# A change to a kernel

A Trainium2 kernel in raw Bass. Each change is traced through the code before it is run; then its result is given, and at the end why.

## The inputs

From the reference program:

~~~python
kernel_name = 'mk_xattn_seq_d1_seqx_r8_1d617c'
~~~

The reference program's inputs, by name, type and shape:

~~~text
x: float32 [64, 64, 256]
ctx_2048: float32 [64, 64, 256]
L0_xattn_ln1_w: float32 [256]
L0_xattn_ln1_b: float32 [256]
L0_xattn_ln2_w: float32 [256]
L0_xattn_ln2_b: float32 [256]
L0_xattn_maa_x: float32 [256]
L0_xattn_maa_w1: float32 [256, 160]
L0_xattn_maa_w2: float32 [5, 32, 256]
L0_xattn_maa_stack: float32 [5, 256]
L0_xattn_time_decay: float32 [256]
L0_xattn_decay_w1: float32 [256, 64]
L0_xattn_decay_w2: float32 [64, 256]
L0_xattn_faaaa: float32 [32, 8]
L0_xattn_Wr: float32 [256, 256]
L0_xattn_Wk: float32 [256, 256]
L0_xattn_Wv: float32 [256, 256]
L0_xattn_Wg: float32 [256, 256]
L0_xattn_Wo: float32 [256, 256]
L0_xattn_gn_w: float32 [256]
L0_xattn_gn_b: float32 [256]
L0_xattn_ffn_maa_k: float32 [256]
L0_xattn_ffn_maa_r: float32 [256]
L0_xattn_ffn_Wk: float32 [256, 256]
L0_xattn_ffn_Wr: float32 [256, 256]
L0_xattn_ffn_Wv: float32 [256, 256]
~~~

## The kernel

This version passes the check below. Parts that the changes do not touch are left out, as marked.

~~~python
from contextlib import ExitStack
import concourse.bass as bass
from concourse import mybir
F32 = mybir.dt.float32
ALU = mybir.AluOpType
ACT = mybir.ActivationFunctionType
B, L, E, H = 64, 64, 256, 32
S = E // H
LORA, DECAY = 32, 64
EPS = 1e-5
P = 128
FOLD, DFOLD = P // LORA, P // DECAY
HF = E // P
SEQS = [4, 6, 8, 8, 8, 8, 8, 8, 6]
FIRST = [sum(SEQS[:c]) for c in range(len(SEQS))]
NCH = len(SEQS)
NB = 8
T = NB * L
TT = T // P
assert sum(SEQS) == B and all(2 <= n <= NB and n * L % P == 0 for n in SEQS)
G4 = P // H
JH = S // G4
NQ = JH * HF
DVE_ORDER = [("rk", 2), ("out", 4), ("sc0", 2), ("cen", 3), ("bonus", 2), ("rs0", 2), ("shift", 1), ("a1", 2),
             ("gate", 3), ("sc1", 2), ("mix0", 1), ("res", 3), ("mix1", 1), ("a2", 2), ("mix2", 1), ("rs1", 2),
             ("sc2", 2), ("mix3", 1), ("rs2", 2), ("shift2", 3), ("a3", 2), ("mix4", 1), ("sc3", 2),
             ("rs3", 2), ("a0", 1), ("att", 2)]
PE_ORDER = [("M", 3), ("CB", 2), ("T1", 1), ("VR", 3), ("S0", 2), ("W1", 1), ("X0", 1), ("WO", 3), ("X1", 1),
            ("P0", 1), ("X2", 1), ("P1", 1), ("X3", 1), ("S1", 2), ("D1", 1), ("T2", 3), ("X4", 1), ("P3", 1),
            ("RR", 3), ("S2", 2), ("KK", 3), ("D2", 1), ("S3", 2), ("Y2", 3), ("P4", 1)]
ACT_ORDER = [("w", 2), ("tg", 2), ("sq", 3), ("xn", 1), ("rstd", 3), ("th", 1), ("st", 0), ("v", 1),
             ("st2", 3), ("k", 1), ("nrm2", 3), ("xn2", 3), ("thd", 1), ("nrm", 0), ("rr", 3), ("kk", 3),
             ("r", 1)]
POOL_ORDER = [("prev1", 1), ("s01", 2), ("rd1", 0), ("s02", 2), ("rd2", 3), ("s03", 2), ("s00", 1),
              ("prev2", 2)]
SP_ORDER = [("lx", 0), ("so", 4), ("lr", 3), ("vst", 1), ("vl0", 1), ("vl1", 1)]
LAGS = 4
VECS = ["ln1_w", "ln1_b", "ln2_w", "ln2_b", "maa_x", "maa0", "maa1", "maa2", "maa3", "maa4",
        "time_decay", "u", "gn_w", "gn_b", "ffn_k", "ffn_r"]
COL = {name: HF * n for n, name in enumerate(VECS)}
MIX_K, MIX_W, MIX_V, MIX_R, MIX_G = range(5)
MIXES = [MIX_V, MIX_K, MIX_W, MIX_R, MIX_G]
LARGE = ["Wv", "Wk", "Wr", "Wg", "Wo", "Fr", "Fk", "Fv"]
def extent(c):
    return SEQS[c], SEQS[c] * L, SEQS[c] * L // P
def build(nc, x, prev, s0, vecs, w1, w2, dw1, dw2, large, consts, out):
    vscr = nc.dram_tensor("v_scratch", [2, E * T], F32, kind="Internal").ap()
    with ExitStack() as ctx:
        def sb(name, shape):
            return ctx.enter_context(nc.sbuf_tensor(name, shape, F32))
        def sem(name):
            return ctx.enter_context(nc.semaphore(name))
        prev_sb = sb("prev_sb", [P, 2, HF, B])
        s0_sb = sb("s0_sb", [P, HF, S, B])
        vec_sb = sb("vec_sb", [P, HF * len(VECS)])
        w1_sb = sb("w1_sb", [P, HF, 5 * LORA])
        w2_sb = sb("w2_sb", [P, 4 + FOLD, E])
        dw1_sb = sb("dw1_sb", [P, HF, DECAY])
        dw2_sb = sb("dw2_sb", [P, DFOLD, E])
        large_sb = sb("large_sb", [P, len(LARGE), HF, E])
        const_sb = sb("const_sb", [P, 2 * P + HF * P + HF * H])
        eps_sb = sb("eps_sb", [P, 1])
        neg_half = sb("neg_half", [P, TT])
        ident = const_sb[:, 0:P]
        head_mean = const_sb[:, P:2 * P]
        sum_k_wide = const_sb[:, 2 * P:2 * P + HF * P].rearrange("p (a m) -> p a m", a=HF)
        sum_k = const_sb[:, 2 * P + HF * P:].rearrange("p (a m) -> p a m", a=HF)
        x_tok = sb("x_tok", [P, 2, TT, E])
# ... lines 69 to 71 left out
        sh1 = sb("sh1", [P, TT])
        xhat = sb("xhat", [P, TT, E])
        xnp = sb("xnp", [P, HF, NB, L + 1])
        sx = sb("sx", [P, HF, T])
        mix = sb("mix", [P, HF, T])
        th = sb("th", [P, 2, T])
        x5 = sb("x5", [P, 3, HF, T])
        v_sb = sb("v_sb", [P, JH, T])
        k_sb = sb("k_sb", [P, 2, HF, T])
        r_sb = sb("r_sb", [P, 2, HF, T])
        w_sb = sb("w_sb", [P, 2, HF, NB, L])
        thd = sb("thd", [P, T // DFOLD])
        sg = sb("sg", [P, 2, JH, T])
        bonus = sb("bonus", [P, 2, JH, T])
        vrep = sb("vrep", [P, HF, S * T])
        kv = sb("kv", [P, 2, G4, NB, L])
        att = sb("att", [P, JH, T])
        sq = sb("sq", [P, JH, T])
# ... lines 90 to 93 left out
        rs2 = sb("rs2", [P, TT])
# ... lines 95 to 99 left out
        ob = sb("ob", [P, TT, E])
        pa = ctx.enter_context(nc.psum_tensor("pa", [P, 2, T], F32))
        pb = ctx.enter_context(nc.psum_tensor("pb", [P, 2, T], F32))
        pc = ctx.enter_context(nc.psum_tensor("pc", [P, 2, T], F32))
        patt = ctx.enter_context(nc.psum_tensor("patt", [P, JH, T], F32))
        pc_tok = pc[:, :, :].rearrange("p a (t e) -> p (a t) e", e=E)
        in_const, in_vec, in_prev, in_w1, in_w2, in_dw, in_s0 = [
            sem(n) for n in ("in_const", "in_vec", "in_prev", "in_w1", "in_w2", "in_dw", "in_s0")]
        in_vk, in_rg, in_late = [sem(n) for n in ("in_vk", "in_rg", "in_late")]
        LARGE_PARTS = [(["Wv", "Wk"], in_vk), (["Wr", "Wg"], in_rg), (["Wo", "Fv"], in_late)]
# ... lines 110 to 112 left out
        begun1, powered1, scale1_ready, begun2, powered2, scale2_ready = [sem(n) for n in ("begun1", "powered1", "scale1_ready", "begun2", "powered2", "scale2_ready")]
        mean1_ready, var1_ready, xhat_ready, sx_ready, mix_ready = [sem(n) for n in ("mean1_ready", "var1_ready", "xhat_ready", "sx_ready", "mix_ready")]
        mixed, x5_ready, rk_ready, bonus_ready, sg_ready = [sem(n) for n in ("mixed", "x5_ready", "rk_ready", "bonus_ready", "sg_ready")]
        kv_ready, state_ready, rs_ready = [sem(n) for n in ("kv_ready", "state_ready", "rs_ready")]
        att_ready, cen_ready, scaled, y_ready, x2_ready = [sem(n) for n in ("att_ready", "cen_ready", "scaled", "y_ready", "x2_ready")]
        mean2_ready, var2_ready, xhat2_ready, sx2_ready, xk_ready, xr_ready = [sem(n) for n in ("mean2_ready", "var2_ready", "xhat2_ready", "sx2_ready", "xk_ready", "xr_ready")]
        gated, out_ready = sem("gated"), sem("out_ready")
        xn_ready, th_ready, v_ready, k_ready, thd_ready, r_ready = [sem(n) for n in ("xn_ready", "th_ready", "v_ready", "k_ready", "thd_ready", "r_ready")]
        e_ready, w_ready, sq_ready, ln_ready, rstd_ready = [sem(n) for n in ("e_ready", "w_ready", "sq_ready", "ln_ready", "rstd_ready")]
        xn2_ready, trr_ready, relu_ready, kk_ready = [sem(n) for n in ("xn2_ready", "trr_ready", "relu_ready", "kk_ready")]
        t1_done, w1_done, x_done, pv_done, pk_done, d1_done, pr_done, d2_done, pg_done, cb_done = [
            sem(n) for n in ("t1_done", "w1_done", "x_done", "pv_done", "pk_done", "d1_done", "pr_done", "d2_done", "pg_done", "cb_done")]
        summed, mean_done, var_done, wo_done, t2_done, rr_done, kk_done, y2_done = [
            sem(n) for n in ("summed", "mean_done", "var_done", "wo_done", "t2_done", "rr_done", "kk_done", "y2_done")]
        e_buf = sb("e_buf", [P, HF, T])
        rk, kk_buf, xhat2, sx2 = th, sq, ob, sq
        def vec(name, half):
            return vec_sb[:, COL[name] + half:COL[name] + half + 1]
        def weight(name, kt):
            return large_sb[:, LARGE.index(name), kt, :]
        def by_seq(ap):
            return ap.rearrange("p (b t) -> p b t", t=L)
        v_in_half = [v_in, sem("v_in1")]
        def x5_slot(n):
            return n % 3
        def summed_mixes(c, n):
            return 4 * c + (n + 1 if n < 2 else n)
        block = ctx.enter_context(nc.Block())
        @block.sync
        def _(sp):
            def tokens(dram, c):
                n = extent(c)[1]
                return dram[FIRST[c] * L:FIRST[c] * L + n, :].rearrange("(t p) e -> p t e", p=P)
            def scratch(c, p):
                n = extent(c)[1]
                return vscr[p, 0:E * n].rearrange("(h d t) -> h d t", h=H, d=S)
            def load_x(c, p):
                if c >= 2:
                    sp.wait_ge(xhat_ready, c - 1)
                sp.dma_start(x_tok[:, p, 0:extent(c)[2]], tokens(x, c)).then_inc(x_in[p], 16)
            def load_large(names, done):
                lo, hi = LARGE.index(names[0]), LARGE.index(names[-1]) + 1
                sp.dma_start(large_sb[:, lo:hi, :, :], large[:, lo:hi]).then_inc(done, 16)
            def load_next(c, p):
                if c >= 2:
                    load_x(c, p)
            def store_v(c, p):
                sp.wait_ge(v_ready, c + 1)
                for j in range(JH):
                    sp.dma_start(scratch(c, p)[:, G4 * j:G4 * (j + 1), :].rearrange("h d t -> d h t"),
                                 v_sb[:, j, 0:extent(c)[1]]).then_inc(v_stored, 16)
            def load_v(c, p, half):
                if half == 0:
                    sp.wait_ge(v_stored, 16 * JH * (c + 1))
                if c >= 1:
                    sp.wait_ge(kv_ready, NQ * (c - 1) + (NQ - 1 if half == 0 else NQ))
                heads = H // HF
                n = extent(c)[1]
                src = scratch(c, p).rearrange("h d t -> h (d t)")[half * heads:(half + 1) * heads]
                src = src.unsqueeze(1).broadcast_to([heads, S, S * n])
                sp.dma_start(vrep[:, half, 0:S * n], src).then_inc(v_in_half[half], 16)
            def load_res(c, p):
                if c >= 1:
                    sp.wait_ge(out_ready, c)
                sp.dma_start(xres[:, 0:extent(c)[2], :], tokens(x, c)).then_inc(res_in, 16)
            def store_out(c, p):
                sp.wait_ge(out_ready, c + 1)
                sp.dma_start(tokens(out, c), ob[:, 0:extent(c)[2], :]).then_inc(out_stored, 16)
            load_x(0, 0)
            sp.dma_start(const_sb[:, :], consts).then_inc(in_const, 16)
            sp.dma_start(vec_sb[:, :], vecs).then_inc(in_vec, 16)
            sp.dma_start(prev_sb[:, :, :, :], prev).then_inc(in_prev, 16)
            sp.dma_start(w1_sb[:, :, :], w1).then_inc(in_w1, 16)
            sp.dma_start(w2_sb[:, :, :], w2).then_inc(in_w2, 16)
            for names, done in LARGE_PARTS[0:2]:
                load_large(names, done)
            sp.dma_start(dw1_sb[:, :, :], dw1).then_inc(in_dw, 16)
            sp.dma_start(dw2_sb[:, :, :], dw2).then_inc(in_dw, 16)
            load_x(1, 1)
            sp.dma_start(s0_sb[:, :, :, :], s0).then_inc(in_s0, 16)
            for names, done in LARGE_PARTS[2:]:
                load_large(names, done)
            stages = {
                "lx": load_next, "vst": store_v, "vl0": lambda c, p: load_v(c, p, 0), "vl1": lambda c, p: load_v(c, p, 1),
                "lr": load_res, "so": store_out}
            for i in range(NCH + LAGS):
                for name, lag in SP_ORDER:
                    if 0 <= i - lag < NCH:
                        stages[name](i - lag, (i - lag) % 2)
            sp.wait_ge(out_stored, 16 * NCH)
            sp.wait_ge(v_stored, 16 * JH * NCH)
        @block.gpsimd
        def _(pool):
# ... lines 206 to 208 left out
            pool.wait_ge(inited, 3)
            def put_prev(c, dst, row, done):
                if c == 0:
                    pool.wait_ge(in_prev, 16)
                nb = extent(c)[0]
                pool.tensor_copy(dst[:, :, 0:nb, 0], prev_sb[:, row, :, FIRST[c]:FIRST[c] + nb]).then_inc(done, 1)
            def token_scale(c, mean, var, rs, sh, begun, powered, done, var_ready, used):
                pool.wait_ge(var_ready, c + 1)
# ... lines 217 to 225 left out
            def put_s0(c, q):
                j, half = divmod(q, HF)
                if c > 0 or q >= 2:
                    pool.wait_ge(summed, NQ * c + q - 1)
                if c == 0 and q == 0:
                    pool.wait_ge(in_s0, 16)
                nb = extent(c)[0]
                pool.tensor_copy(kv[:, q % 2, :, 0:nb, 0],
                                 s0_sb[:, half, G4 * j:G4 * (j + 1), FIRST[c]:FIRST[c] + nb]).then_inc(s0_put, 1)
            def a_prev(c):
                if c >= 1:
                    pool.wait_ge(x5_ready, 4 * c)
                    pool.wait_ge(d1_done, c)
                put_prev(c, xnp, 1, prev1_put)
            def c_prev(c):
                if c >= 1:
                    pool.wait_ge(xk_ready, c)
                put_prev(c, xn2p, 0, prev2_put)
# ... lines 244 to 253 left out
        def _(dve):
            def a_shift(c, p):
                dve.wait_ge(xn_ready, c + 1)
                nb, n = extent(c)[0:2]
                dve.wait_ge(prev1_put, c + 1)
                dve.tensor_tensor(sx[:, :, 0:n].rearrange("p a (b t) -> p a b t", t=L),
                                  xnp[:, :, 0:nb, 0:L], xnp[:, :, 0:nb, 1:L + 1], ALU.subtract).then_inc(sx_ready, 1)
                dve.wait_ge(sx_ready, c + 1)
                if c >= 1:
                    dve.wait_ge(w1_done, c)
                for a in range(HF):
                    ins = dve.scalar_tensor_tensor(out=by_seq(mix[:, a, 0:n]), in0=by_seq(sx[:, a, 0:n]), scalar=vec("maa_x", a),
                                                   in1=xnp[:, a, 0:nb, 1:L + 1], op0=ALU.mult, op1=ALU.add)
                ins.then_inc(mix_ready, 1)
            def a_mix(c, p, n):
                g = MIXES[n]
                nb, nt = extent(c)[0:2]
                src = pa if n == 0 else pb
                dve.wait_ge(x_done, 5 * c + n + 1)
                if n >= 3:
                    dve.wait_ge([pv_done, pk_done][n - 3], c + 1)
                elif c >= 1:
                    dve.wait_ge([pr_done, pg_done, d1_done][n], c)
                slot = x5_slot(n)
                for a in range(HF):
                    ins = dve.scalar_tensor_tensor(out=x5[:, slot, a, 0:nt], in0=src[:, a, 0:nt], scalar=vec(f"maa{g}", a),
                                                   in1=sx[:, a, 0:nt], op0=ALU.add, op1=ALU.mult)
                ins.then_inc(mixed, 1)
                if g == MIX_W:
                    return
                dve.wait_ge(mixed, 5 * c + n + 1)
                dst = x5[:, slot, :, 0:nt].rearrange("p a (b t) -> p a b t", t=L)
                dve.tensor_tensor(dst, dst, xnp[:, :, 0:nb, 1:L + 1], ALU.add).then_inc(x5_ready, 1)
            def a_rk(c, p):
                dve.wait_ge(r_ready, c + 1)
                dve.wait_ge(k_ready, c + 1)
                dve.wait_ge(x_done, 5 * (c + 1))
                n = extent(c)[1]
                for a in range(HF):
                    ins = dve.scalar_tensor_tensor(out=rk[:, a, 0:n], in0=r_sb[:, p, a, 0:n], scalar=vec("u", a),
                                                   in1=k_sb[:, p, a, 0:n], op0=ALU.mult, op1=ALU.mult)
                ins.then_inc(rk_ready, 1)
            def a_bonus(c, p):
                dve.wait_ge(cb_done, c + 1)
                if c >= 2:
                    dve.wait_ge(att_ready, c - 1)
                n = extent(c)[1]
                dve.tensor_tensor(bonus[:, p, :, 0:n], v_sb[:, :, 0:n], pb[:, 0:1, 0:n].broadcast_to([P, JH, n]), ALU.mult).then_inc(bonus_ready, 1)
            def b_products(c, p, q):
                j, half = divmod(q, HF)
                dve.wait_ge(k_ready, c + 1)
                dve.wait_ge(v_in_half[half], 16 * (c + 1))
                if c > 0 or q >= 2:
                    dve.wait_ge(summed, NQ * c + q - 1)
                nb, n = extent(c)[0:2]
                kk = by_seq(k_sb[:, p, half, 0:n])[:, :, 0:L - 1]
                vv = vrep[:, half, 0:S * n].rearrange("p (d b t) -> p d b t", d=S, t=L)
                for d in range(G4):
                    ins = dve.tensor_tensor(kv[:, q % 2, d, 0:nb, 1:L], vv[:, G4 * j + d, :, 0:L - 1], kk, ALU.mult)
                ins.then_inc(kv_ready, 1)
            def b_scan(c, p, q):
                dve.wait_ge(kv_ready, NQ * c + q + 1)
                dve.wait_ge(s0_put, NQ * c + q + 1)
                dve.wait_ge(w_ready, c + 1)
                nb = extent(c)[0]
                for d in range(G4):
                    flat = kv[:, q % 2, d, 0:nb].rearrange("p b t -> p (b t)")
                    ins = dve.tensor_tensor_scan(flat, w_sb[:, p, q % HF, 0:nb].rearrange("p b t -> p (b t)"), flat, 0.0, ALU.mult, ALU.add)
                ins.then_inc(state_ready, 1)
            def b_read(c, p, q):
                dve.wait_ge(state_ready, NQ * c + q + 1)
                dve.wait_ge(r_ready, c + 1)
                nb, n = extent(c)[0:2]
                flat = kv[:, q % 2, :, 0:nb].rearrange("p d b t -> p d (b t)")
                dve.tensor_tensor(flat, flat, r_sb[:, p, q % HF:q % HF + 1, 0:n].broadcast_to([P, G4, n]), ALU.mult).then_inc(rs_ready, 1)
            def c_att(c, p):
                dve.wait_ge(summed, NQ * (c + 1))
                if c >= 1:
                    dve.wait_ge(wo_done, c)
                dve.wait_ge(bonus_ready, c + 1)
                n = extent(c)[1]
                dve.tensor_tensor(att[:, :, 0:n], patt[:, :, 0:n], bonus[:, p, :, 0:n], ALU.add).then_inc(att_ready, 1)
            def c_center(c, p):
                dve.wait_ge(mean_done, c + 1)
                n = extent(c)[1]
                dve.tensor_tensor(att[:, :, 0:n], att[:, :, 0:n], pc[:, 0:1, 0:n].broadcast_to([P, JH, n]), ALU.subtract).then_inc(cen_ready, 1)
            def c_gate(c, p):
                dve.wait_ge(rstd_ready, c + 1)
# ... lines 342 to 352 left out
            def c_res(c, p):
                dve.wait_ge(wo_done, c + 1)
                dve.wait_ge(res_in, 16 * (c + 1))
                n = extent(c)[2]
                dve.tensor_tensor(xres[:, 0:n, :], xres[:, 0:n, :], pc_tok[:, 0:n], ALU.add).then_inc(x2_ready, 1)
            def c_shift(c, p):
                dve.wait_ge(xn2_ready, c + 1)
                nb, n = extent(c)[0:2]
                dve.wait_ge(prev2_put, c + 1)
                dve.tensor_tensor(sx2[:, :, 0:n].rearrange("p a (b t) -> p a b t", t=L),
                                  xn2p[:, :, 0:nb, 0:L], xn2p[:, :, 0:nb, 1:L + 1], ALU.subtract).then_inc(sx2_ready, 1)
                dve.wait_ge(sx2_ready, c + 1)
                for dst, name, done in ((xr, "ffn_r", xr_ready), (xk, "ffn_k", xk_ready)):
                    for a in range(HF):
                        ins = dve.scalar_tensor_tensor(out=by_seq(dst[:, a, 0:n]), in0=by_seq(sx2[:, a, 0:n]), scalar=vec(name, a),
                                                       in1=xn2p[:, a, 0:nb, 1:L + 1], op0=ALU.mult, op1=ALU.add)
                    ins.then_inc(done, 1)
            def c_out(c, p):
                dve.wait_ge(y2_done, c + 1)
                dve.wait_ge(trr_ready, c + 1)
                n = extent(c)[2]
                dve.scalar_tensor_tensor(out=trr[:, 0:n, :], in0=trr[:, 0:n, :], scalar=1.0, in1=pc_tok[:, 0:n],
                                         op0=ALU.add, op1=ALU.mult).then_inc(gated, 1)
                dve.wait_ge(gated, c + 1)
                dve.scalar_tensor_tensor(out=ob[:, 0:n, :], in0=trr[:, 0:n, :], scalar=0.5, in1=xres[:, 0:n, :],
                                         op0=ALU.mult, op1=ALU.add).then_inc(out_ready, 1)
            dve.wait_ge(in_vec, 16)
            stages = {
                "shift": a_shift, "rk": a_rk, "bonus": a_bonus,
                **{f"mix{n}": (lambda c, p, n=n: a_mix(c, p, n)) for n in range(5)},
                **{f"a{q}": (lambda c, p, q=q: b_products(c, p, q)) for q in range(NQ)},
                **{f"sc{q}": (lambda c, p, q=q: b_scan(c, p, q)) for q in range(NQ)},
                **{f"rs{q}": (lambda c, p, q=q: b_read(c, p, q)) for q in range(NQ)},
                "att": c_att, "cen": c_center, "gate": c_gate, "res": c_res, "shift2": c_shift, "out": c_out}
            for i in range(NCH + LAGS):
                for name, lag in DVE_ORDER:
# ... lines 389 to 391 left out
        def _(act):
            def normed(c, src, dst, w, b, done):
                nb, n = extent(c)[0:2]
                for a in range(HF):
                    ins = act.activation(dst[:, a, 0:nb, 1:L + 1], by_seq(src[:, a, 0:n]), ACT.Identity,
                                         bias=vec(b, a), scale=vec(w, a))
                ins.then_inc(done, 1)
            def moments(c, src, mean, var, scratch, mean_ready, var_ready, used):
                if c >= 1:
                    act.wait_ge(used, c)
# ... lines 402 to 408 left out
            def a_moments(c, p):
                act.wait_ge(x_in[p], 16 * (c // 2 + 1))
                if c >= 1:
                    act.wait_ge(t1_done, c)
                moments(c, x_tok[:, p], mean1, var1, xhat, mean1_ready, var1_ready, scale1_ready)
            def c_moments(c, p):
                act.wait_ge(x2_ready, c + 1)
                if c >= 1:
                    act.wait_ge(out_stored, 16 * c)
                moments(c, xres, mean2, var2, xhat2, mean2_ready, var2_ready, scale2_ready)
            def normalize(c, src, rs, sh, dst, scale_ready, done):
                act.wait_ge(scale_ready, c + 1)
                for t in range(extent(c)[2]):
                    ins = act.activation(dst[:, t, :], src[:, t, :], ACT.Identity, scale=rs[:, t:t + 1],
                                         bias=sh[:, t:t + 1])
                ins.then_inc(done, 1)
            def a_norm(c, p):
                normalize(c, x_tok[:, p], rs1, sh1, xhat, scale1_ready, xhat_ready)
            def c_norm(c, p):
                normalize(c, xres, rs2, sh2, xhat2, scale2_ready, xhat2_ready)
            def a_xn(c, p):
                act.wait_ge(t1_done, c + 1)
                if c >= 1:
                    act.wait_ge(x5_ready, 4 * c)
                    act.wait_ge(d1_done, c)
                normed(c, pa, xnp, "ln1_w", "ln1_b", xn_ready)
            def a_tanh(c, p):
                act.wait_ge(w1_done, c + 1)
                if c >= 1:
                    act.wait_ge(cb_done, c)
                n = extent(c)[1]
                act.activation(th[:, 0, 0:n], pb[:, 0, 0:n], ACT.Tanh)
                act.activation(th[:, 1, 0:n // FOLD], pb[:, 1, 0:n // FOLD], ACT.Tanh).then_inc(th_ready, 1)
            def a_v(c, p):
                act.wait_ge(pv_done, c + 1)
                if c >= 1:
                    act.wait_ge(bonus_ready, c)
                    act.wait_ge(v_stored, 16 * JH * c)
                n = extent(c)[1]
                act.activation(v_sb[:, :, 0:n], pa[:, :, 0:n], ACT.Copy).then_inc(v_ready, 1)
            def a_k(c, p):
                act.wait_ge(pk_done, c + 1)
                if c >= 2:
                    act.wait_ge(kv_ready, NQ * (c - 1))
                n = extent(c)[1]
                act.activation(k_sb[:, p, :, 0:n], pa[:, :, 0:n], ACT.Copy).then_inc(k_ready, 1)
            def a_thd(c, p):
                act.wait_ge(d1_done, c + 1)
                nf = extent(c)[1] // DFOLD
                act.activation(thd[:, 0:nf], pa[:, 0, 0:nf], ACT.Tanh).then_inc(thd_ready, 1)
            def a_r(c, p):
                act.wait_ge(pr_done, c + 1)
                if c >= 2:
                    act.wait_ge(rs_ready, NQ * (c - 1))
                n = extent(c)[1]
                act.activation(r_sb[:, p, :, 0:n], pa[:, :, 0:n], ACT.Copy).then_inc(r_ready, 1)
# ... lines 465 to 480 left out
            def a_gate(c, p):
                act.wait_ge(pg_done, c + 1)
                if c >= 2:
                    act.wait_ge(y_ready, c - 1)
                n = extent(c)[1]
                act.activation(sg[:, p, :, 0:n], pa[:, :, 0:n], ACT.Silu).then_inc(sg_ready, 1)
            def c_sq(c, p):
                act.wait_ge(cen_ready, c + 1)
                n = extent(c)[1]
                act.activation(sq[:, :, 0:n], att[:, :, 0:n], ACT.Square).then_inc(sq_ready, 1)
            def c_rstd(c, p):
                act.wait_ge(var_done, c + 1)
                if c >= 1:
                    act.wait_ge(scaled, c)
                n = extent(c)[1]
                act.activation(rstd[:, 0:n], pc[:, 1, 0:n], ACT.Ln, bias=eps_sb[:, 0:1]).then_inc(ln_ready, 1)
                act.wait_ge(ln_ready, c + 1)
                act.activation(rstd[:, 0:n], rstd[:, 0:n], ACT.Exp, scale=-0.5).then_inc(rstd_ready, 1)
            def c_xn(c, p):
                act.wait_ge(t2_done, c + 1)
                if c >= 1:
                    act.wait_ge(xk_ready, c)
                normed(c, pc, xn2p, "ln2_w", "ln2_b", xn2_ready)
            def c_rr(c, p):
                act.wait_ge(rr_done, c + 1)
                if c >= 1:
                    act.wait_ge(out_ready, c)
                n = extent(c)[2]
                act.activation(trr[:, 0:n, :], pc_tok[:, 0:n], ACT.Tanh, scale=0.5).then_inc(trr_ready, 1)
            def c_kk(c, p):
                act.wait_ge(kk_done, c + 1)
                if c >= 1:
                    act.wait_ge(y2_done, c)
                n = extent(c)[1]
                act.activation(kk_buf[:, :, 0:n], pc[:, :, 0:n], ACT.Relu).then_inc(relu_ready, 1)
                act.wait_ge(relu_ready, c + 1)
                act.activation(kk_buf[:, :, 0:n], kk_buf[:, :, 0:n], ACT.Square).then_inc(kk_ready, 1)
            act.wait_ge(in_vec, 16)
            act.wait_ge(inited, 3)
            stages = {
                "st": a_moments, "st2": c_moments, "nrm": a_norm, "xn": a_xn, "th": a_tanh, "v": a_v, "k": a_k, "thd": a_thd, "r": a_r, "w": a_w, "tg": a_gate,
                "sq": c_sq, "rstd": c_rstd, "nrm2": c_norm, "xn2": c_xn, "rr": c_rr, "kk": c_kk}
            for i in range(NCH + LAGS):
                for name, lag in ACT_ORDER:
                    if 0 <= i - lag < NCH:
                        stages[name](i - lag, (i - lag) % 2)
        @block.tensor
        def _(pe):
            def transposes(c, dst, src, done):
                for a in range(HF):
                    for t in range(extent(c)[2]):
                        ins = pe.transpose(dst[:, a, t * P:(t + 1) * P], src[:, t, a * P:(a + 1) * P], ident)
                ins.then_inc(done, 1)
            def project(c, dst, w, src, done):
                n = extent(c)[1]
                for m in range(HF):
                    for a in range(HF):
                        ins = pe.matmul(dst[:, m, 0:n], w(a)[:, m * P:(m + 1) * P], src[:, a, 0:n], start=(a == 0), stop=(a == HF - 1))
                ins.then_inc(done, 1)
            def project_tok(c, w, src, done):
                for t in range(extent(c)[2]):
                    for a in range(HF):
                        ins = pe.matmul(pc_tok[:, t], src[:, a, t * P:(t + 1) * P], w(a), start=(a == 0), stop=(a == HF - 1))
                ins.then_inc(done, 1)
            def t1(c, p):
                pe.wait_ge(xhat_ready, c + 1)
                if c >= 1:
                    pe.wait_ge(sg_ready, c)
                transposes(c, pa, xhat, t1_done)
            def w1_unit(c, p):
                if c == 0:
                    pe.wait_ge(in_w1, 16)
# ... lines 553 to 558 left out
                nf = n // FOLD
                for a in range(HF):
                    for f in range(FOLD):
                        ins = pe.matmul(pb[f * LORA:(f + 1) * LORA, 1, 0:nf], w1_sb[:, a, P:P + LORA],
                                        mix[:, a, f * nf:(f + 1) * nf], start=(a == 0), stop=(a == HF - 1))
                ins.then_inc(w1_done, 1)
            def x_unit(c, p, n):
                g = MIXES[n]
                if n == 0:
                    pe.wait_ge(th_ready, c + 1)
                    pe.wait_ge(xn_ready, c + 1)
                    if c == 0:
                        pe.wait_ge(in_w2, 16)
                elif n >= 2:
                    pe.wait_ge(mixed, 5 * c + n)
                dst = pa if n == 0 else pb
                nt = extent(c)[1]
                nf = nt // FOLD
                for m in range(HF):
                    if g < 4:
                        ins = pe.matmul(dst[:, m, 0:nt], w2_sb[:, g, m * P:(m + 1) * P], th[:, 0, 0:nt], start=True, stop=True)
                        continue
                    for f in range(FOLD):
                        ins = pe.matmul(dst[:, m, f * nf:(f + 1) * nf], w2_sb[:, g + f, m * P:(m + 1) * P], th[:, 1, 0:nf],
                                        start=True, stop=True)
                ins.then_inc(x_done, 1)
            def p_unit(c, p, n, name, freed, done):
                pe.wait_ge(x5_ready, summed_mixes(c, n))
                if c == 0 and n in (0, 3):
                    pe.wait_ge(in_vk if n == 0 else in_rg, 16)
                if freed is not None:
                    pe.wait_ge(freed, c + 1)
                project(c, pa, lambda a: weight(name, a), x5[:, x5_slot(n)], done)
            def d1(c, p):
                pe.wait_ge(mixed, 5 * c + 3)
                pe.wait_ge(k_ready, c + 1)
                if c == 0:
                    pe.wait_ge(in_dw, 32)
                n = extent(c)[1]
                nf, bf = n // DFOLD, extent(c)[0] // DFOLD
                for a in range(HF):
                    for f in range(DFOLD):
                        pe.matmul(pa[f * DECAY:(f + 1) * DECAY, 0, 0:nf], dw1_sb[:, a, :],
                                  xnp[:, a, f * bf:(f + 1) * bf, 1:L + 1], start=(a == 0), stop=False)
                for a in range(HF):
                    for f in range(DFOLD):
                        ins = pe.matmul(pa[f * DECAY:(f + 1) * DECAY, 0, 0:nf], dw1_sb[:, a, :],
                                        x5[:, x5_slot(2), a, f * nf:(f + 1) * nf], start=False, stop=(a == HF - 1))
                ins.then_inc(d1_done, 1)
            def d2(c, p):
                pe.wait_ge(thd_ready, c + 1)
                pe.wait_ge(mixed, 5 * (c + 1))
                n = extent(c)[1]
                nf = n // DFOLD
                for m in range(HF):
                    for f in range(DFOLD):
                        ins = pe.matmul(pb[:, m, f * nf:(f + 1) * nf], dw2_sb[:, f, m * P:(m + 1) * P], thd[:, 0:nf],
                                        start=True, stop=True)
                ins.then_inc(d2_done, 1)
            def cb(c, p):
                pe.wait_ge(rk_ready, c + 1)
                pe.wait_ge(e_ready, c + 1)
                n = extent(c)[1]
                for a in range(HF):
                    ins = pe.matmul(pb[:, 0, 0:n], sum_k_wide[:, a, :], rk[:, a, 0:n], start=(a == 0), stop=(a == HF - 1))
                ins.then_inc(cb_done, 1)
            def sums(c, p, q):
                j, half = divmod(q, HF)
                pe.wait_ge(rs_ready, NQ * c + q + 1)
                if q == 0 and c >= 1:
                    pe.wait_ge(att_ready, c)
                nb, n = extent(c)[0:2]
                for d in range(G4):
                    ins = pe.matmul(patt[d * H:(d + 1) * H, j, 0:n], sum_k[:, half, :],
                                    kv[:, q % 2, d, 0:nb].rearrange("p b t -> p (b t)"), start=(half == 0), stop=(half == HF - 1))
                ins.then_inc(summed, 1)
            def mean(c, p):
                pe.wait_ge(att_ready, c + 1)
                if c >= 1:
                    pe.wait_ge(gated, c)
                n = extent(c)[1]
                for j in range(JH):
                    ins = pe.matmul(pc[:, 0, 0:n], head_mean, att[:, j, 0:n], start=(j == 0), stop=(j == JH - 1))
                ins.then_inc(mean_done, 1)
            def var(c, p):
                pe.wait_ge(sq_ready, c + 1)
                n = extent(c)[1]
                for j in range(JH):
                    ins = pe.matmul(pc[:, 1, 0:n], head_mean, sq[:, j, 0:n], start=(j == 0), stop=(j == JH - 1))
                ins.then_inc(var_done, 1)
            def wo(c, p):
                if c == 0:
                    pe.wait_ge(in_late, 16)
                pe.wait_ge(y_ready, c + 1)
                project_tok(c, lambda a: weight("Wo", a), att, wo_done)
            def t2(c, p):
                pe.wait_ge(xhat2_ready, c + 1)
                transposes(c, pc, xhat2, t2_done)
            def rr(c, p):
                pe.wait_ge(xr_ready, c + 1)
                project_tok(c, lambda a: weight("Fr", a), xr, rr_done)
            def kk(c, p):
                pe.wait_ge(xk_ready, c + 1)
                pe.wait_ge(trr_ready, c + 1)
                project(c, pc, lambda a: weight("Fk", a), xk, kk_done)
            def y2(c, p):
                pe.wait_ge(kk_ready, c + 1)
                project_tok(c, lambda a: weight("Fv", a), kk_buf, y2_done)
            pe.wait_ge(in_const, 16)
            stages = {
                "T1": t1, "W1": w1_unit, **{f"X{n}": (lambda c, p, n=n: x_unit(c, p, n)) for n in range(5)},
                "P0": lambda c, p: p_unit(c, p, 0, "Wv", None, pv_done),
                "P1": lambda c, p: p_unit(c, p, 1, "Wk", v_ready, pk_done),
                "D1": d1, "D2": d2, "CB": cb,
                "P3": lambda c, p: p_unit(c, p, 3, "Wr", thd_ready, pr_done),
                "P4": lambda c, p: p_unit(c, p, 4, "Wg", r_ready, pg_done),
                **{f"S{q}": (lambda c, p, q=q: sums(c, p, q)) for q in range(NQ)},
# ... lines 676 to 680 left out
def kernel(x, ctx_2048, **w):
# ... lines 682 to 686 left out
    def halves(a):
        return np.ascontiguousarray(a.reshape(HF, P, -1).transpose(1, 0, 2))
    def dh(a):
        return a.reshape(*a.shape[:-1], H, S).swapaxes(-1, -2).reshape(a.shape)
    by_name = {"ln1_w": w["ln1_w"], "ln1_b": w["ln1_b"], "ln2_w": w["ln2_w"], "ln2_b": w["ln2_b"], "maa_x": w["maa_x"],
               **{f"maa{g}": w["maa_stack"][g] for g in range(5)}, "time_decay": w["time_decay"],
               "u": w["faaaa"].reshape(E), "gn_w": dh(w["gn_w"]), "gn_b": dh(w["gn_b"]),
               "ffn_k": w["ffn_maa_k"], "ffn_r": w["ffn_maa_r"]}
    vecs = np.concatenate([by_name[n].reshape(HF, P).T for n in VECS], axis=1)
    w1 = w["maa_w1"]
    w2 = np.zeros((P, 4 + FOLD, E), np.float32)
    for g in range(4):
        w2[LORA * g:LORA * (g + 1), g] = w["maa_w2"][g]
    for f in range(FOLD):
        w2[LORA * f:LORA * (f + 1), 4 + f] = w["maa_w2"][4]
    dw2 = np.zeros((P, DFOLD, E), np.float32)
    for f in range(DFOLD):
        dw2[DECAY * f:DECAY * (f + 1), f] = w["decay_w2"]
    mats = {"Wr": w["Wr"].T, "Wk": w["Wk"].T, "Wv": dh(w["Wv"].T), "Wg": dh(w["Wg"].T), "Wo": dh(w["Wo"]).T,
            "Fk": w["ffn_Wk"].T, "Fr": w["ffn_Wr"].T, "Fv": w["ffn_Wv"].T}
    large = np.stack([halves(mats[n]) for n in LARGE], axis=1)
    prev = np.stack([halves(state[:, row].T) for row in range(2)], axis=1)
    s0 = halves(state[:, 2:2 + S].reshape(B, E, S).transpose(1, 2, 0).reshape(E, S * B))
    rows = np.arange(P)
# ... lines 711 to 718 left out
    for name in list(arrays):
        a = np.ascontiguousarray(arrays.pop(name))
        arrays["in_" + name] = a
        args.append(nc.dram_tensor("in_" + name, a.shape, F32, kind="ExternalInput").ap())
    args.append(nc.dram_tensor("out", (B * L, E), F32, kind="ExternalOutput").ap())
# ... lines 724 to 727 left out
~~~

## The check

Each version is built for the chip and then run in the instruction-level simulator with its race detector on. The run must end, and the outputs must be finite and agree with the reference within bounds. A version can fail by a data race, a semaphore race, a deadlock, NaN or inf, wrong values, a read of memory that it has not written, or a refusal by the build. The simulator fills memory that was never written with NaN and refuses most reads of bytes that still belong to an earlier tile.

## Change 1, to the kernel above

~~~diff
--- before.py
+++ after.py
@@ -23,9 +23,9 @@
 NQ = JH * HF
 DVE_ORDER = [("rk", 2), ("out", 4), ("sc0", 2), ("cen", 3), ("bonus", 2), ("rs0", 2), ("shift", 1), ("a1", 2),
              ("gate", 3), ("sc1", 2), ("mix0", 1), ("res", 3), ("mix1", 1), ("a2", 2), ("mix2", 1), ("rs1", 2),
-             ("sc2", 2), ("mix3", 1), ("rs2", 2), ("shift2", 3), ("a3", 2), ("mix4", 1), ("sc3", 2),
+             ("sc2", 2), ("mix3", 1), ("add3", 1), ("rs2", 2), ("shift2", 3), ("a3", 2), ("mix4", 1), ("sc3", 2),
              ("rs3", 2), ("a0", 1), ("att", 2)]
-PE_ORDER = [("M", 3), ("CB", 2), ("T1", 1), ("VR", 3), ("S0", 2), ("W1", 1), ("X0", 1), ("WO", 3), ("X1", 1),
+PE_ORDER = [("M", 3), ("CB", 2), ("T1", 1), ("VR", 3), ("S0", 2), ("W1", 1), ("X01", 1), ("WO", 3),
             ("P0", 1), ("X2", 1), ("P1", 1), ("X3", 1), ("S1", 2), ("D1", 1), ("T2", 3), ("X4", 1), ("P3", 1),
             ("RR", 3), ("S2", 2), ("KK", 3), ("D2", 1), ("S3", 2), ("Y2", 3), ("P4", 1)]
 ACT_ORDER = [("w", 2), ("tg", 2), ("sq", 3), ("xn", 1), ("rstd", 3), ("th", 1), ("st", 0), ("v", 1),
@@ -54,11 +54,12 @@
         s0_sb = sb("s0_sb", [P, HF, S, B])
         vec_sb = sb("vec_sb", [P, HF * len(VECS)])
         w1_sb = sb("w1_sb", [P, HF, 5 * LORA])
-        w2_sb = sb("w2_sb", [P, 4 + FOLD, E])
+        w2_sb, w24_sb = sb("w2_sb", [P, E]), sb("w24_sb", [P, E])
         dw1_sb = sb("dw1_sb", [P, HF, DECAY])
-        dw2_sb = sb("dw2_sb", [P, DFOLD, E])
+        dw2_sb = sb("dw2_sb", [P, E])
         large_sb = sb("large_sb", [P, len(LARGE), HF, E])
         const_sb = sb("const_sb", [P, 2 * P + HF * P + HF * H])
+        sum_u_wide = sb("sum_u_wide", [P, HF, P])
         eps_sb = sb("eps_sb", [P, 1])
         neg_half = sb("neg_half", [P, TT])
         ident = const_sb[:, 0:P]
@@ -75,7 +76,7 @@
         sx = sb("sx", [P, HF, T])
         mix = sb("mix", [P, HF, T])
         th = sb("th", [P, 2, T])
-        x5 = sb("x5", [P, 3, HF, T])
+        x5 = sb("x5", [P, 4, HF, T])
         v_sb = sb("v_sb", [P, JH, T])
         k_sb = sb("k_sb", [P, 2, HF, T])
         r_sb = sb("r_sb", [P, 2, HF, T])
@@ -116,7 +117,7 @@
         kv_ready, state_ready, rs_ready = [sem(n) for n in ("kv_ready", "state_ready", "rs_ready")]
         att_ready, cen_ready, scaled, y_ready, x2_ready = [sem(n) for n in ("att_ready", "cen_ready", "scaled", "y_ready", "x2_ready")]
         mean2_ready, var2_ready, xhat2_ready, sx2_ready, xk_ready, xr_ready = [sem(n) for n in ("mean2_ready", "var2_ready", "xhat2_ready", "sx2_ready", "xk_ready", "xr_ready")]
-        gated, out_ready = sem("gated"), sem("out_ready")
+        gated, out_ready, u_put = sem("gated"), sem("out_ready"), sem("u_put")
         xn_ready, th_ready, v_ready, k_ready, thd_ready, r_ready = [sem(n) for n in ("xn_ready", "th_ready", "v_ready", "k_ready", "thd_ready", "r_ready")]
         e_ready, w_ready, sq_ready, ln_ready, rstd_ready = [sem(n) for n in ("e_ready", "w_ready", "sq_ready", "ln_ready", "rstd_ready")]
         xn2_ready, trr_ready, relu_ready, kk_ready = [sem(n) for n in ("xn2_ready", "trr_ready", "relu_ready", "kk_ready")]
@@ -124,8 +125,7 @@
             sem(n) for n in ("t1_done", "w1_done", "x_done", "pv_done", "pk_done", "d1_done", "pr_done", "d2_done", "pg_done", "cb_done")]
         summed, mean_done, var_done, wo_done, t2_done, rr_done, kk_done, y2_done = [
             sem(n) for n in ("summed", "mean_done", "var_done", "wo_done", "t2_done", "rr_done", "kk_done", "y2_done")]
-        e_buf = sb("e_buf", [P, HF, T])
-        rk, kk_buf, xhat2, sx2 = th, sq, ob, sq
+        rk, kk_buf, xhat2, sx2, e_buf = th, sq, ob, sq, mix
         def vec(name, half):
             return vec_sb[:, COL[name] + half:COL[name] + half + 1]
         def weight(name, kt):
@@ -134,7 +134,7 @@
             return ap.rearrange("p (b t) -> p b t", t=L)
         v_in_half = [v_in, sem("v_in1")]
         def x5_slot(n):
-            return n % 3
+            return n % 4
         def summed_mixes(c, n):
             return 4 * c + (n + 1 if n < 2 else n)
         block = ctx.enter_context(nc.Block())
@@ -183,11 +183,12 @@
             sp.dma_start(vec_sb[:, :], vecs).then_inc(in_vec, 16)
             sp.dma_start(prev_sb[:, :, :, :], prev).then_inc(in_prev, 16)
             sp.dma_start(w1_sb[:, :, :], w1).then_inc(in_w1, 16)
-            sp.dma_start(w2_sb[:, :, :], w2).then_inc(in_w2, 16)
+            sp.dma_start(w2_sb[:, :], w2[0]).then_inc(in_w2, 16)
+            sp.dma_start(w24_sb[:, :], w2[1]).then_inc(in_w2, 16)
             for names, done in LARGE_PARTS[0:2]:
                 load_large(names, done)
             sp.dma_start(dw1_sb[:, :, :], dw1).then_inc(in_dw, 16)
-            sp.dma_start(dw2_sb[:, :, :], dw2).then_inc(in_dw, 16)
+            sp.dma_start(dw2_sb[:, :], dw2).then_inc(in_dw, 16)
             load_x(1, 1)
             sp.dma_start(s0_sb[:, :, :, :], s0).then_inc(in_s0, 16)
             for names, done in LARGE_PARTS[2:]:
@@ -261,38 +262,48 @@
                 dve.wait_ge(sx_ready, c + 1)
                 if c >= 1:
                     dve.wait_ge(w1_done, c)
+                    dve.wait_ge(w_ready, c)
                 for a in range(HF):
                     ins = dve.scalar_tensor_tensor(out=by_seq(mix[:, a, 0:n]), in0=by_seq(sx[:, a, 0:n]), scalar=vec("maa_x", a),
                                                    in1=xnp[:, a, 0:nb, 1:L + 1], op0=ALU.mult, op1=ALU.add)
                 ins.then_inc(mix_ready, 1)
+            def mix_half(c, n, a, src):
+                g, nt = MIXES[n], extent(c)[1]
+                return dve.scalar_tensor_tensor(out=x5[:, x5_slot(n), a, 0:nt], in0=src[:, 0:nt], scalar=vec(f"maa{g}", a),
+                                                in1=sx[:, a, 0:nt], op0=ALU.add, op1=ALU.mult)
+            def add_xn(c, n):
+                nb, nt = extent(c)[0:2]
+                dst = x5[:, x5_slot(n), :, 0:nt].rearrange("p a (b t) -> p a b t", t=L)
+                dve.tensor_tensor(dst, dst, xnp[:, :, 0:nb, 1:L + 1], ALU.add).then_inc(x5_ready, 1)
             def a_mix(c, p, n):
-                g = MIXES[n]
-                nb, nt = extent(c)[0:2]
+                dve.wait_ge(x_done, 4 * c + (4 if n == 4 else 1))
+                if n == 4:
+                    dve.wait_ge(pv_done, c + 1)
+                elif c >= 1:
+                    dve.wait_ge(pg_done if n == 0 else pk_done, c)
                 src = pa if n == 0 else pb
-                dve.wait_ge(x_done, 5 * c + n + 1)
-                if n >= 3:
-                    dve.wait_ge([pv_done, pk_done][n - 3], c + 1)
-                elif c >= 1:
-                    dve.wait_ge([pr_done, pg_done, d1_done][n], c)
-                slot = x5_slot(n)
-                for a in range(HF):
-                    ins = dve.scalar_tensor_tensor(out=x5[:, slot, a, 0:nt], in0=src[:, a, 0:nt], scalar=vec(f"maa{g}", a),
-                                                   in1=sx[:, a, 0:nt], op0=ALU.add, op1=ALU.mult)
+                for a in range(HF):
+                    ins = mix_half(c, n, a, src[:, a])
+                at = {0: 1, 1: 2, 4: 5}[n]
                 ins.then_inc(mixed, 1)
-                if g == MIX_W:
-                    return
-                dve.wait_ge(mixed, 5 * c + n + 1)
-                dst = x5[:, slot, :, 0:nt].rearrange("p a (b t) -> p a b t", t=L)
-                dve.tensor_tensor(dst, dst, xnp[:, :, 0:nb, 1:L + 1], ALU.add).then_inc(x5_ready, 1)
+                dve.wait_ge(mixed, 5 * c + at)
+                add_xn(c, n)
+            def a_mix_pair(c, p, a):
+                dve.wait_ge(x_done, 4 * c + 2 + a)
+                if a == 0 and c >= 1:
+                    dve.wait_ge(d1_done, c)
+                    dve.wait_ge(pr_done, c)
+                mix_half(c, 2, a, pb[:, 0])
+                mix_half(c, 3, a, pb[:, 1]).then_inc(mixed, 1)
+            def a_add3(c, p):
+                dve.wait_ge(mixed, 5 * c + 4)
+                add_xn(c, 3)
             def a_rk(c, p):
                 dve.wait_ge(r_ready, c + 1)
                 dve.wait_ge(k_ready, c + 1)
-                dve.wait_ge(x_done, 5 * (c + 1))
-                n = extent(c)[1]
-                for a in range(HF):
-                    ins = dve.scalar_tensor_tensor(out=rk[:, a, 0:n], in0=r_sb[:, p, a, 0:n], scalar=vec("u", a),
-                                                   in1=k_sb[:, p, a, 0:n], op0=ALU.mult, op1=ALU.mult)
-                ins.then_inc(rk_ready, 1)
+                dve.wait_ge(x_done, 4 * (c + 1))
+                n = extent(c)[1]
+                dve.tensor_tensor(rk[:, :, 0:n], r_sb[:, p, :, 0:n], k_sb[:, p, :, 0:n], ALU.mult).then_inc(rk_ready, 1)
             def a_bonus(c, p):
                 dve.wait_ge(cb_done, c + 1)
                 if c >= 2:
@@ -306,11 +317,9 @@
                 if c > 0 or q >= 2:
                     dve.wait_ge(summed, NQ * c + q - 1)
                 nb, n = extent(c)[0:2]
-                kk = by_seq(k_sb[:, p, half, 0:n])[:, :, 0:L - 1]
+                kk = by_seq(k_sb[:, p, half, 0:n])[:, :, 0:L - 1].unsqueeze(1).broadcast_to([P, G4, nb, L - 1])
                 vv = vrep[:, half, 0:S * n].rearrange("p (d b t) -> p d b t", d=S, t=L)
-                for d in range(G4):
-                    ins = dve.tensor_tensor(kv[:, q % 2, d, 0:nb, 1:L], vv[:, G4 * j + d, :, 0:L - 1], kk, ALU.mult)
-                ins.then_inc(kv_ready, 1)
+                dve.tensor_tensor(kv[:, q % 2, :, 0:nb, 1:L], vv[:, G4 * j:G4 * (j + 1), :, 0:L - 1], kk, ALU.mult).then_inc(kv_ready, 1)
             def b_scan(c, p, q):
                 dve.wait_ge(kv_ready, NQ * c + q + 1)
                 dve.wait_ge(s0_put, NQ * c + q + 1)
@@ -379,7 +388,8 @@
             dve.wait_ge(in_vec, 16)
             stages = {
                 "shift": a_shift, "rk": a_rk, "bonus": a_bonus,
-                **{f"mix{n}": (lambda c, p, n=n: a_mix(c, p, n)) for n in range(5)},
+                **{f"mix{n}": (lambda c, p, n=n: a_mix(c, p, n)) for n in (0, 1, 4)},
+                "mix2": lambda c, p: a_mix_pair(c, p, 0), "mix3": lambda c, p: a_mix_pair(c, p, 1), "add3": a_add3,
                 **{f"a{q}": (lambda c, p, q=q: b_products(c, p, q)) for q in range(NQ)},
                 **{f"sc{q}": (lambda c, p, q=q: b_scan(c, p, q)) for q in range(NQ)},
                 **{f"rs{q}": (lambda c, p, q=q: b_read(c, p, q)) for q in range(NQ)},
@@ -517,6 +527,10 @@
                 act.activation(kk_buf[:, :, 0:n], kk_buf[:, :, 0:n], ACT.Square).then_inc(kk_ready, 1)
             act.wait_ge(in_vec, 16)
             act.wait_ge(inited, 3)
+            act.wait_ge(in_const, 16)
+            for a in range(HF):
+                ins = act.activation(sum_u_wide[:, a], sum_k_wide[:, a], ACT.Copy, scale=vec("u", a))
+            ins.then_inc(u_put, 1)
             stages = {
                 "st": a_moments, "st2": c_moments, "nrm": a_norm, "xn": a_xn, "th": a_tanh, "v": a_v, "k": a_k, "thd": a_thd, "r": a_r, "w": a_w, "tg": a_gate,
                 "sq": c_sq, "rstd": c_rstd, "nrm2": c_norm, "xn2": c_xn, "rr": c_rr, "kk": c_kk}
@@ -562,24 +576,30 @@
                         ins = pe.matmul(pb[f * LORA:(f + 1) * LORA, 1, 0:nf], w1_sb[:, a, P:P + LORA],
                                         mix[:, a, f * nf:(f + 1) * nf], start=(a == 0), stop=(a == HF - 1))
                 ins.then_inc(w1_done, 1)
-            def x_unit(c, p, n):
-                g = MIXES[n]
-                if n == 0:
-                    pe.wait_ge(th_ready, c + 1)
-                    pe.wait_ge(xn_ready, c + 1)
-                    if c == 0:
-                        pe.wait_ge(in_w2, 16)
-                elif n >= 2:
-                    pe.wait_ge(mixed, 5 * c + n)
-                dst = pa if n == 0 else pb
-                nt = extent(c)[1]
-                nf = nt // FOLD
-                for m in range(HF):
-                    if g < 4:
-                        ins = pe.matmul(dst[:, m, 0:nt], w2_sb[:, g, m * P:(m + 1) * P], th[:, 0, 0:nt], start=True, stop=True)
-                        continue
+            def lora_half(c, n, a, dst):
+                g, nt = MIXES[n], extent(c)[1]
+                rows = slice(g * LORA, (g + 1) * LORA)
+                return pe.matmul(dst[:, 0:nt], w2_sb[rows, a * P:(a + 1) * P], th[rows, 0, 0:nt], start=True, stop=True)
+            def x01(c, p):
+                pe.wait_ge(th_ready, c + 1)
+                pe.wait_ge(xn_ready, c + 1)
+                if c == 0:
+                    pe.wait_ge(in_w2, 32)
+                for a in range(HF):
+                    lora_half(c, 0, a, pa[:, a])
+                    ins = lora_half(c, 1, a, pb[:, a])
+                ins.then_inc(x_done, 1)
+            def x23(c, p, a):
+                pe.wait_ge(mixed, 5 * c + 2 + a)
+                lora_half(c, 2, a, pb[:, 0])
+                lora_half(c, 3, a, pb[:, 1]).then_inc(x_done, 1)
+            def x4(c, p):
+                pe.wait_ge(mixed, 5 * c + 4)
+                nf = extent(c)[1] // FOLD
+                for turn in range(HF):
                     for f in range(FOLD):
-                        ins = pe.matmul(dst[:, m, f * nf:(f + 1) * nf], w2_sb[:, g + f, m * P:(m + 1) * P], th[:, 1, 0:nf],
+                        rows, a = slice(f * LORA, (f + 1) * LORA), (f + turn) % HF
+                        ins = pe.matmul(pb[:, a, f * nf:(f + 1) * nf], w24_sb[rows, a * P:(a + 1) * P], th[rows, 1, 0:nf],
                                         start=True, stop=True)
                 ins.then_inc(x_done, 1)
             def p_unit(c, p, n, name, freed, done):
@@ -590,7 +610,7 @@
                     pe.wait_ge(freed, c + 1)
                 project(c, pa, lambda a: weight(name, a), x5[:, x5_slot(n)], done)
             def d1(c, p):
-                pe.wait_ge(mixed, 5 * c + 3)
+                pe.wait_ge(mixed, 5 * c + 4)
                 pe.wait_ge(k_ready, c + 1)
                 if c == 0:
                     pe.wait_ge(in_dw, 32)
@@ -610,17 +630,20 @@
                 pe.wait_ge(mixed, 5 * (c + 1))
                 n = extent(c)[1]
                 nf = n // DFOLD
-                for m in range(HF):
+                for turn in range(HF):
                     for f in range(DFOLD):
-                        ins = pe.matmul(pb[:, m, f * nf:(f + 1) * nf], dw2_sb[:, f, m * P:(m + 1) * P], thd[:, 0:nf],
+                        rows, m = slice(f * DECAY, (f + 1) * DECAY), (f + turn) % HF
+                        ins = pe.matmul(pb[:, m, f * nf:(f + 1) * nf], dw2_sb[rows, m * P:(m + 1) * P], thd[rows, 0:nf],
                                         start=True, stop=True)
                 ins.then_inc(d2_done, 1)
             def cb(c, p):
                 pe.wait_ge(rk_ready, c + 1)
+                if c == 0:
+                    pe.wait_ge(u_put, 1)
                 pe.wait_ge(e_ready, c + 1)
                 n = extent(c)[1]
                 for a in range(HF):
-                    ins = pe.matmul(pb[:, 0, 0:n], sum_k_wide[:, a, :], rk[:, a, 0:n], start=(a == 0), stop=(a == HF - 1))
+                    ins = pe.matmul(pb[:, 0, 0:n], sum_u_wide[:, a, :], rk[:, a, 0:n], start=(a == 0), stop=(a == HF - 1))
                 ins.then_inc(cb_done, 1)
             def sums(c, p, q):
                 j, half = divmod(q, HF)
@@ -666,7 +689,7 @@
                 project_tok(c, lambda a: weight("Fv", a), kk_buf, y2_done)
             pe.wait_ge(in_const, 16)
             stages = {
-                "T1": t1, "W1": w1_unit, **{f"X{n}": (lambda c, p, n=n: x_unit(c, p, n)) for n in range(5)},
+                "T1": t1, "W1": w1_unit, "X01": x01, "X2": lambda c, p: x23(c, p, 0), "X3": lambda c, p: x23(c, p, 1), "X4": x4,
                 "P0": lambda c, p: p_unit(c, p, 0, "Wv", None, pv_done),
                 "P1": lambda c, p: p_unit(c, p, 1, "Wk", v_ready, pk_done),
                 "D1": d1, "D2": d2, "CB": cb,
@@ -694,14 +717,8 @@
                "ffn_k": w["ffn_maa_k"], "ffn_r": w["ffn_maa_r"]}
     vecs = np.concatenate([by_name[n].reshape(HF, P).T for n in VECS], axis=1)
     w1 = w["maa_w1"]
-    w2 = np.zeros((P, 4 + FOLD, E), np.float32)
-    for g in range(4):
-        w2[LORA * g:LORA * (g + 1), g] = w["maa_w2"][g]
-    for f in range(FOLD):
-        w2[LORA * f:LORA * (f + 1), 4 + f] = w["maa_w2"][4]
-    dw2 = np.zeros((P, DFOLD, E), np.float32)
-    for f in range(DFOLD):
-        dw2[DECAY * f:DECAY * (f + 1), f] = w["decay_w2"]
+    w2 = np.stack([w["maa_w2"][0:4].reshape(P, E), np.concatenate([w["maa_w2"][4]] * FOLD)])
+    dw2 = np.concatenate([w["decay_w2"]] * DFOLD)
     mats = {"Wr": w["Wr"].T, "Wk": w["Wk"].T, "Wv": dh(w["Wv"].T), "Wg": dh(w["Wg"].T), "Wo": dh(w["Wo"]).T,
             "Fk": w["ffn_Wk"].T, "Fr": w["ffn_Wr"].T, "Fv": w["ffn_Wv"].T}
     large = np.stack([halves(mats[n]) for n in LARGE], axis=1)
~~~

### Trace

1. Hunks in order.
- Orders: `add3` joins `DVE_ORDER`; `X0` and `X1` become `X01`.
- Buffers: `w2_sb` is split into `w2_sb` and `w24_sb`; `dw2_sb` shrinks; `sum_u_wide` is new; `x5` goes from 3 slots to 4.
- `u_put` is new; `e_buf` now aliases `mix`; `x5_slot` is `n % 4`.
- SP: two DMAs feed `in_w2`; `dw2` is 2-D.
- DVE: `a_shift` gains a `w_ready` wait. The mixes become `mix_half`, `add_xn`, `a_mix`, `a_mix_pair` and `a_add3`. `a_rk` drops u. `b_products` becomes one instruction.
- ACT: builds `sum_u_wide` before its loop.
- PE: `lora_half`, `x01`, `x23` and `x4` replace `x_unit`. `d1` waits `5c + 4`. `d2` takes 64-row operands. `cb` reads `sum_u_wide`.
- Host: `w2` and `dw2` are packed without zero padding.

2. Space per partition in bytes: `w2` 8192 to 2048, `dw2` 2048 to 1024, `sum_u_wide` +1024, `x5` +4096, `e_buf` -4096. The net is -6144, so space is not at risk.

3. Do the counts of `x_done` and `mixed` agree? `x01`, `x23(0)`, `x23(1)` and `x4` give 4c+1 to 4c+4. DVE waits `4 * c + (4 if n == 4 else 1)` and `4 * c + 2 + a`, which match. `mixed` goes mix0=1, mix1=2, pair 0=3, pair 1=4, mix4=5, matching `{0: 1, 1: 2, 4: 5}`. For c=0 `x23` waits 2 and 3, `x4` 4, `d2` 5; for c=8 these become 42, 43, 44 and 45. `x5_ready` rises on mix0, mix1, add3, mix4, so `summed_mixes` 1, 2, 3, 4 for n = 0, 1, 3, 4 holds.

4. Is an `x5` slot overwritten while PE reads it? Slots for n=0..4 are 0, 1, 2, 3, 0. Mix0 waits `pg_done` c, covering the previous P4 on slot 0. Mix1 waits `pk_done` c for slot 1. The pair at a=0 waits `d1_done` and `pr_done` for slots 2 and 3. Mix4 waits `pv_done` c+1, so P0 has left slot 0. The old n=3 wait on `pv_done` belonged to the old slot 0 and is no longer needed there.

5. Can PE overwrite PSUM under a DVE or ACT read? `x01` fills `pa` after `xn_ready` and `pb` after `th_ready`, whose tanh reads cover both `pb` banks. `x23(0)` waits mix1; `x23(1)` waits pair 0, whose incrementing instruction is the later of the two `pb` reads on a FIFO engine; `x4` waits pair 1. P0 waits mix0's addition, which follows the `pa` reads.

6. Does `e_buf = mix` collide? Shapes are equal, [P, HF, T]. `a_shift` for c waits `w_ready` c, meaning chunk c-1's decay. The body of `a_w` is left out, so its own waits are not judged. At iteration i, `w` at lag 2 stands first on ACT, and `sc0` before `shift` already needs the same `w_ready`, so the added wait creates no new cycle.

7. Does the new order deadlock? PE: X01, WO, P0 (mix0), X2 (mix1), P1 (mix1's addition and `v_ready`), X3 (pair 0), S1, D1 (pair 1), T2, X4. DVE: mix0, res, mix1, a2, mix2, rs1, sc2, mix3, add3, rs2, shift2, a3, mix4. `res` needs WO, issued ahead of P0. Mix2 needs X2 and mix3 needs X3; neither waits on D1 of the same chunk. `shift2` needs T2 through `xn2`, and D1 ahead of T2 needs mix3, already past. `a3` needs S1. P3 needs `add3`, which precedes `rs2`. No cycle appears.

8. `a_rk` without u: `cb` contracts with `sum_k_wide * u` per partition, the same sum. `sum_u_wide` is written after `in_const` and `in_vec`, and `cb` waits `u_put` at c=0. ACT takes a [128,1] scale, so the operand is legal. `a_rk` overwrites `th` only after `x_done` 4(c+1), past X4.

9. `b_products`: each operand has free dims [4, nb, 63]; `a_shift` already uses three free dims on `tensor_tensor`. Step 0 over d repeats an input only. Coverage of columns 1..63 is unchanged.

10. Packed weights: rows 32g of `w2_sb` hold `maa_w2[g]`, matched with `th[rows, 0]`. `w24_sb` repeats `maa_w2[4]` for f=0..3 against `th[rows, 1]`. `dw2_sb` repeats `decay_w2` at rows 0 and 64. The dropped terms were zeros, so values agree. Both `in_w2` DMAs are awaited by 32. Row starts 0/32/64/96 are legal by the Trainium skill's TensorE page.

11. Removing the padding changes the matmuls from 128 rows to 32- or 64-row tiles. Can different row tiles then meet in one bank? `pa` and `pb` are two banks each, since T=512 fp32 is 2 KiB. `x01` issues pa bank 0 (rows 64), pb bank 0 (rows 0), pa bank 1 (rows 64), pb bank 1 (rows 0): no bank twice. `x23` issues rows 32 to pb bank 0 and rows 96 to pb bank 1. The next `x23` waits on `mixed`. These are apart.

12. `x4` uses `rows, a = slice(f * LORA, (f + 1) * LORA), (f + turn) % HF`. Turn 0: f=0 rows 0 bank 0; f=1 rows 32 bank 1; f=2 rows 64 bank 0; f=3 rows 96 bank 1. Turn 1: rows 0 bank 1, rows 32 bank 0, rows 64 bank 1, rows 96 bank 0. So f=0 and f=2 write pb bank 0 from different row tiles, and f=3 of turn 0 is followed directly by f=0 of turn 1 in bank 1. Every output spans 128 partitions, so all four quadrants coincide. Columns `f * nf:(f + 1) * nf` are disjoint, with nf 64 for c=0 and 128 for full chunks.

13. Does anything order those writes? There is no wait inside the two loops; only the final matmul increments `x_done`. The TensorE page says distinct row groups run concurrently, starts about 4 ns apart, with matmuls starting and ending in program order. In-order ends do not stop overlap: f=2 may start about 8 ns after f=0, while 64 columns take at least 27 ns. The Trainium skill's PSUM page says different row tiles may not access one bank at the same time, that software must keep them apart, and that disjoint columns still collide. Four row tiles over two banks cannot avoid it by alternation.

14. `d2` has the same shape: (rows 0, bank 0), (rows 64, bank 1), (rows 0, bank 1), (rows 64, bank 0). The second and third are adjacent, share bank 1 and differ in row tile, with no wait between. The old `x_unit` and `d2` used all 128 rows, so they had one row tile. `w1_unit` and `sums` split columns only, which the page allows.

15. Weighing: semaphores, slots, values, space and order all close. The one fault found is unordered row-tile writes into one PSUM bank, first in `x4` of chunk 0 and then in `d2`. Whether the race detector follows row tiles inside one engine is not shown, which leaves real room for a pass. The forecast is a PSUM bank conflict reported at `x4`.

Verdict before the run: it fails with a data race (chance of passing: 44 in 100).

### Result

The version failed with a data race.

~~~text
PsumBankConflict: PSUM bank conflict (core 0): PE WRITE(pb) and the earlier PE WRITE(pb) both use PSUM bank 2, partitions 0-31, and nothing orders them: the earlier instruction is PE instruction #39 and engine PE is only synchronized with PE instructions through #30. PSUM collision: two Tensor Engine matmuls from different row tiles (stationary operands at SBUF partitions 0 and 64, tiling mode 32x128) write the same PSUM bank quadrant (partitions 0-127 and 0-127) without ordering. The PE array runs different row tiles of one tiling mode concurrently; on trn2 this is NRT error 1004 (PSUM_COLLISION) at 4 or more fp32 columns per matmul and silently wrong sums at 1-2 columns.
Prior Instruction I-2352 :  PE Matmult wait:S[mixed]>=4 out=[dt.float32@pb_set:[[1024, 128], [1, 64]]] in=[dt.float32@th_set+512:[[1024, 32], [1, 64]], dt.float32@w24_sb_set:[[256, 32], [1, 128]]] start_tensor_calc=True stop_tensor_calc=True tile_size=(32, 128) tile_position=(0, 0) 
Current Instruction I-2354 :  PE Matmult out=[dt.float32@pb_set+128:[[1024, 128], [1, 64]]] in=[dt.float32@th_set+66048:[[1024, 32], [1, 64]], dt.float32@w24_sb_set+16384:[[256, 32], [1, 128]]] start_tensor_calc=True stop_tensor_calc=True tile_size=(32, 128) tile_position=(64, 0) 
~~~

## Trying a fix

Steps 12 to 14 found this. I-2352 is `x4` of chunk 0 at f=0, tile position (0, 0); I-2354 is f=2 at (64, 0), `pb+128`, both in bank 2. PE is ordered only through #30, not #39. The repair tried here puts completion waits between row tiles, also in `d2`.

~~~diff
--- before.py
+++ after.py
@@ -119,4 +119,5 @@
         mean2_ready, var2_ready, xhat2_ready, sx2_ready, xk_ready, xr_ready = [sem(n) for n in ("mean2_ready", "var2_ready", "xhat2_ready", "sx2_ready", "xk_ready", "xr_ready")]
         gated, out_ready, u_put = sem("gated"), sem("out_ready"), sem("u_put")
+        x4_turned, d2_turned = sem("x4_turned"), sem("d2_turned")
         xn_ready, th_ready, v_ready, k_ready, thd_ready, r_ready = [sem(n) for n in ("xn_ready", "th_ready", "v_ready", "k_ready", "thd_ready", "r_ready")]
         e_ready, w_ready, sq_ready, ln_ready, rstd_ready = [sem(n) for n in ("e_ready", "w_ready", "sq_ready", "ln_ready", "rstd_ready")]
@@ -597,10 +598,12 @@
                 pe.wait_ge(mixed, 5 * c + 4)
                 nf = extent(c)[1] // FOLD
-                for turn in range(HF):
-                    for f in range(FOLD):
-                        rows, a = slice(f * LORA, (f + 1) * LORA), (f + turn) % HF
+                for f in range(FOLD):
+                    rows = slice(f * LORA, (f + 1) * LORA)
+                    if f > 0:
+                        pe.wait_ge(x4_turned, (FOLD - 1) * c + f)
+                    for a in range(HF):
                         ins = pe.matmul(pb[:, a, f * nf:(f + 1) * nf], w24_sb[rows, a * P:(a + 1) * P], th[rows, 1, 0:nf],
                                         start=True, stop=True)
-                ins.then_inc(x_done, 1)
+                    ins.then_inc(x_done if f == FOLD - 1 else x4_turned, 1)
             def p_unit(c, p, n, name, freed, done):
                 pe.wait_ge(x5_ready, summed_mixes(c, n))
@@ -631,10 +634,12 @@
                 n = extent(c)[1]
                 nf = n // DFOLD
-                for turn in range(HF):
-                    for f in range(DFOLD):
-                        rows, m = slice(f * DECAY, (f + 1) * DECAY), (f + turn) % HF
+                for f in range(DFOLD):
+                    rows = slice(f * DECAY, (f + 1) * DECAY)
+                    if f > 0:
+                        pe.wait_ge(d2_turned, (DFOLD - 1) * c + f)
+                    for m in range(HF):
                         ins = pe.matmul(pb[:, m, f * nf:(f + 1) * nf], dw2_sb[rows, m * P:(m + 1) * P], thd[rows, 0:nf],
                                         start=True, stop=True)
-                ins.then_inc(d2_done, 1)
+                    ins.then_inc(d2_done if f == DFOLD - 1 else d2_turned, 1)
             def cb(c, p):
                 pe.wait_ge(rk_ready, c + 1)
~~~

Each row tile now writes both banks, and the next waits until it has completed. `x4_turned` gains 3 per chunk against waits 3c+1 to 3c+3; `d2_turned` gains 1 against c+1. Every wait follows its own increment on PE, so no cycle arises. `x_done` and `d2_done` still rise once per unit. The remaining risk is a later fault that the first stop hid, such as in the left-out body of `a_w`; a pass is likely. Chance of passing: 87 in 100.

The patched version passed the check.

The pass bears out the cause and the waits in `x4`; the `d2` waits cure the same slip by the rule, but no run tested them alone. The patched version was not run on a chip. It cures the fault and keeps the packed weights. It gives up overlap: in `x4` and `d2`, row tiles that wrote different banks could run together, and now each waits for the one before. No other printed place needs mending.

## Why change 1 failed

The rule stands in the message and in the Trainium skill's PSUM page: different row tiles of one tiling mode may not write one bank quadrant concurrently, and software must order them. Before the change the zero-padded weights made every matmul of `x_unit` and `d2` use all 128 rows, hence one row tile.

A chip would be harmed: the page measured error 1004 at 4 or more columns, and here there are 64. This kernel was not run on a chip.

The trace in hindsight. Steps 12 and 13 decided it, and they hold.

Step 15's open doubt, whether the detector follows row tiles inside one engine, is settled: it does. Step 14's second fault, in `d2`, follows from the same rule but was not reached before the patch mended it. The patched version passed with `x01`, `x23`, the existing counts, the slots, the `e_buf` alias, `a_rk`, `b_products` and all packed weights as change 1 left them. Step 6 left the body of `a_w` unjudged; the run with it passed.

To carry over. When zero-padded full-row matmuls are cut to 32- or 64-row operands, list for every matmul its start row and PSUM bank: two different start rows of one tiling mode into one bank quadrant need the earlier matmul to be complete before the later one starts, even at disjoint columns on the one engine. A chain of waits that is already there, as between `x01` and the first `x23` unit, is enough; where there is none, add a wait.
